# A change to a kernel

A Trainium2 kernel in raw Bass. Each change is traced through the code before it is run; then its result is given, and at the end why.

## The inputs

From the reference program:

~~~python
kernel_name = 'mk_xattn_seq_d2_seqx_r8_39a634'
~~~

The reference program's inputs, by name, type and shape:

~~~text
x: float32 [16, 64, 256]
ctx_2048: float32 [16, 64, 256]
mask_BxS2_bf1: bool [16, 64]
L0_xattn_w_qk: float32 [64, 64]
L0_xattn_w_v: float32 [64, 64]
L0_xattn_b_v: float32 [64]
L0_xattn_w_t: float32 [64, 64]
L0_xattn_b_t: float32 [64]
L1_xattn_ln1_w: float32 [256]
L1_xattn_ln1_b: float32 [256]
L1_xattn_q_w: float32 [256, 256]
L1_xattn_q_b: float32 [256]
L1_xattn_k_w: float32 [256, 256]
L1_xattn_k_b: float32 [256]
L1_xattn_v_w: float32 [256, 256]
L1_xattn_v_b: float32 [256]
L1_xattn_cproj_w: float32 [256, 256]
L1_xattn_cproj_b: float32 [256]
L1_xattn_ln2_w: float32 [256]
L1_xattn_ln2_b: float32 [256]
L1_xattn_fc_w: float32 [256, 1024]
L1_xattn_fc_b: float32 [1024]
L1_xattn_proj_w: float32 [1024, 256]
L1_xattn_proj_b: float32 [256]
~~~

## The kernel

This version passes the check below. Parts that the changes do not touch are left out, as marked.

~~~python
from contextlib import ExitStack
import concourse.bass as bass
from concourse import mybir
F32 = mybir.dt.float32
F32R = mybir.dt.float32r
U8 = mybir.dt.uint8
BF16 = mybir.dt.bfloat16
ALU = mybir.AluOpType
ACT = mybir.ActivationFunctionType
AX = mybir.AxisListType
P = 128
BANK = 512
EXP_LN_SET = 6
MASKED = -3.3895313892515355e38
LN_EPS = 1e-5
COLSUM_EPS = 1e-7
LN1_W, LN1_B, Q_B, K_B, V_B, LN2_W, LN2_B = range(0, 14, 2)
FC_B = 14
L0_BV, L0_BT = 22, 23
VEC_ROWS = 24
def xattn_two_layers(nc, A, out):
    B, C, D = A["x"].shape
    H = 16
    HD = D // H
    FF = A["L1_xattn_fc_w"].shape[1]
    N = B // 2
    HALVES = 2
    NH = N // HALVES
    TOK = NH * P
    G = D // P
    J = P // (2 * HD)
    HP = G * J
    M = FF // P
    SCALE = float(HD) ** -0.5
    W = BANK
    WPARTS = 2 * G * FF // W
    with ExitStack() as ctx:
        def sb(name, shape, dt=F32):
            return ctx.enter_context(nc.sbuf_tensor(name, shape, dt))
        def sem(name):
            return ctx.enter_context(nc.semaphore(name))
# ... lines 42 to 50 left out
        ones = sb("ones", [P, P])
# ... lines 52 to 59 left out
        wv = sb("wv", [P, G, D])
        wc = sb("wc", [P, G, D])
        wstage = sb("wstage", [P, 2, W])
        wfc = [sb("wfc_hi", [P, G, FF], F32R), sb("wfc_lo", [P, G, FF], F32R)]
        wpj = [sb("wpj_hi", [P, M, D], F32R), sb("wpj_lo", [P, M, D], F32R)]
        cproj_b = sb("cproj_b", [P, D])
        proj_b = sb("proj_b", [P, D])
        mask8 = sb("mask8", [P, N, C], U8)
        maskrow = sb("maskrow", [P, N, C], BF16)
        is_row = sb("is_row", [P, 2])
        select = sb("select", [P, 2, C], BF16)
        rows = sb("rows", [P, N, D])
        ys = sb("ys", [P, N, D])
# ... lines 73 to 82 left out
        csln = sb("csln", [P, D])
        csinv = sb("csinv", [P, D])
        mixn = sb("mixn", [P, D])
        rin = sb("rin", [P, 2, D])
        rout = sb("rout", [P, D])
        stats = sb("stats", [P, 2, 6])
        mv = sb("mv", [P, 2, 2])
        vareps = sb("vareps", [P, 2, 1])
        rstd = sb("rstd", [P, 2, 1])
        shift = sb("shift", [P, 2, 1])
        xn = sb("xn", [P, 2, D])
        x1T = sb("x1T", [P, G, TOK])
        queries = sb("queries", [P, G, N * P])
        probs = sb("probs", [P, 2, G * BANK])
        smax = sb("smax", [P, H])
        psums = sb("psums", [P, 2, H])
        pinv = sb("pinv", [P, 2, H])
        prT = sb("prT", [P, HP, P])
        hdT = sb("hdT", [P, G, P])
        hn = sb("hn", [P, 2, D])
        hidf = sb("hidf", [P, G, P])
        hidT = [sb("hidT_hi", [P, G, N * P], F32R), sb("hidT_lo", [P, G, N * P], F32R)]
        act_ff = ys[:, 0:4, :].rearrange("p (k a) d -> p k (a d)", k=2)
        ff = [sb("ff_hi", [P, M, TOK], F32R), sb("ff_lo", [P, M, TOK], F32R)]
        psum = ctx.enter_context(nc.psum_tensor("psum", [P, 8, BANK], F32))
        PROJ0, ENERGY, MIX, WTX, TURN, FILL = 0, 1, 3, 5, 6, 7
        MLP_BANKS = [4, 5, 4, 5]
        SETUP_WT, SETUP_GRAM, SETUP_WTV, SETUP_VEC0, SETUP_WTBV, SETUP_VEC = 6, 5, 3, 4, 4, 6
        PROBST, HEADS = 4, 6
# ... lines 112 to 115 left out
        w_loaded = {k: sem("w_loaded_" + k) for k in ("k", "v", "q", "c", "cb", "pb", "mask")}
        part_loaded = [sem("part_loaded0"), sem("part_loaded1")]
        diag_zeroed, ones_ready, ident_ready, zeros_ready = map(sem, ("diag_zeroed", "ones_ready", "ident_ready",
                                                                      "zeros_ready"))
        vec0_turned, vec0_ready, vec_turned, vec_ready, wt_turned, wt_ready = map(sem, (
            "vec0_turned", "vec0_ready", "vec_turned", "vec_ready", "wt_turned", "wt_ready"))
        bv_ready, gram_made, gram_ready, wtv_made, wtv_ready, wtbv_made, wtbv_ready = map(sem, (
            "bv_ready", "gram_made", "gram_ready", "wtv_made", "wtv_ready", "wtbv_made", "wtbv_ready"))
        mask_ready, mask_zeroed, is_row_ready, select_ready, parity_ready, keys_b_ready, stored = map(sem, (
            "mask_ready", "mask_zeroed", "is_row_ready", "select_ready", "parity_ready", "keys_b_ready",
                                                                   "stored"))
        S = {k: sem(k) for k in (
            "part_hi part_lo ctx_turned ctx_ready keys_made keys_ready values_made values_ready "
            "proj_made proj_ready energy_made energy_max energy_exp rowsum_inv scaled_u mixed wtx_made colsum_ln "
            "colsum_inv mix_normed relu_in relu_out x1_ready x1_stats x1_meanvar x1_vareps x1_rstd x1_normed x1_turned "
            "x1t_ready queries_made queries_ready x1_plus_bias scores_made scores_max scores_shifted "
            "probs_exp probs_sum probs_inv probs_ready probs_turned probst_ready heads_made heads_ready attn_made "
            "hidden_ready hid_stats hid_meanvar hid_vareps hid_rstd hid_shift hid_normed hid_turned hidf_ready hid_hi hid_lo "
            "hid_plus_bias fc_made gelu_ready ff_hi ff_lo mlp_made out_ready").split()}
        def wait(eng, name, count):
            if count > 0:
                eng.wait_ge(S[name], count)
        def bank(n):
            return psum[:, n, :]
        def halfbank(n, k):
            return psum[:, n, k * D:(k + 1) * D]
        def col(i):
            return vec[:, i:i + 1]
        def pairs(t, a, b):
            return t[2 * a:2 * b].rearrange("(n e) c m -> (e c) n m", e=2)
        LOADS = [(0, 1), (1, NH), (NH, N)]
        def landed(eng, sems, n):
            for (a, b), s in zip(LOADS, sems):
                if a <= n < b:
                    eng.wait_ge(s, 16)
        def part(c):
            if c < WPARTS // 2:
                g, b = c * W // FF, c % (FF // W)
                return wstage[:, c % 2, :], wfc[0][:, g, b * W:(b + 1) * W], wfc[1][:, g, b * W:(b + 1) * W]
            m = (c - WPARTS // 2) * (W // D)
            return (wstage[:, c % 2, :].rearrange("p (m n) -> p m n", n=D), wpj[0][:, m:m + W // D, :],
                    wpj[1][:, m:m + W // D, :])
        HEAD_HALVES = [slice(0, H // 2), slice(H // 2, H)]
        scores_ps = psum[:, 0:J, 0:G * P]
        probsT_ps = psum[:, PROBST:PROBST + 2, :].rearrange("p a (b t) -> p (a b) t", t=P)
        AT = N + 1
        STEPS = range(-1, AT + N + 3)
        UNITS = [(kind, h, i) for h in range(HALVES) for kind in ("ctx", "keys", "values") for i in range(2)]
        FILL_E = {0: 1}
        FILL_A = {-1: 0, 1: 3, 2: 5, 4: 6, 6: 7, AT + 2: 11}
        FILL_B = {0: 2, 1: 4, N - 1: 8}
        FILL_C = {N: 9, AT: 10}
        UNITS_BEFORE = [9, 11]
        WARM_UP = 6
        SPLIT = {1: 0, 2: 1, 3: 2, 4: 3, 5: 4, 6: 5, 7: 6, AT + 5: 7}
        MLP = {AT + 6.6: [("fc", 0), ("fc", 1)], AT + 7: [("fc", 2)], AT + 7.3: [("fc", 3)],
               AT + 7.6: [("fc", 4), ("fc", 5)], AT + 8: [("fc", 6)], AT + 8.3: [("fc", 7)], AT + 8.6: [("pj", 0)],
               AT + 9: [("pj", 1)], AT + 10: [("pj", 2)], AT + 10.6: [("pj", 3)]}
        def queries_bank(h, g):
            return FILL if g == 1 else (PROJ0, TURN)[h]
        def units(at, t):
            return [UNITS[at[t]]] if t in at else []
        block = ctx.enter_context(nc.Block())
        def load_vec(eng, layer, name, at, done):
            v = A[f"L{layer}_xattn_" + name]
            if layer == 0:
                dst = vec0_rows[at - L0_BV:at - L0_BV + 1, :].rearrange("r (e c) -> r e c", e=2)
                src = v.rearrange("(r o c) -> r o c", r=1, o=1).broadcast_to([1, 2, C])
            else:
                dst, src = vec_rows[at:at + v.shape[0] // P, :], v.rearrange("(r p) -> r p", p=P)
            eng.dma_start(dst, src).then_inc(done, 16)
        def load_twice(eng, name, w, done):
            src = A["L0_xattn_" + name].rearrange("(o c) m -> o c m", o=1).broadcast_to([2, C, C])
            eng.dma_start(w[:], src).then_inc(done, 16)
        def load_weight(eng, name, w, s):
            eng.dma_start(w[:], A["L1_xattn_" + name].rearrange("(g p) n -> p g n", p=P)).then_inc(w_loaded[s], 16)
        def load_pairs(eng, name, dst, sems, i):
            a, b = LOADS[i]
            eng.dma_start(dst[:, a:b, :], pairs(A[name], a, b)).then_inc(sems[i], 16)
        @block.sync
        def _(sp):
# ... lines 197 to 219 left out
            for n in range(N):
                wait(sp, "out_ready", n + 1)
                sp.dma_start(pairs(out, n, n + 1), rows[:, n:n + 1, :]).then_inc(stored, 16)
            sp.wait_ge(stored, N * 16)
        @block.gpsimd
        def _(pool):
            pool.memset(ones[:], 1.0).then_inc(ones_ready, 1)
            pool.wait_ge(ones_ready, 1)
            pool.affine_select(out=ident[:], in_=ones[:], compare_op=ALU.is_equal, fill=0.0, base=0,
                               pattern=[[-1, P]], channel_multiplier=1).then_inc(ident_ready, 1)
            load_vec(pool, 0, "b_v", L0_BV, vec0_loaded)
            load_vec(pool, 0, "b_t", L0_BT, vec0_loaded)
            pool.memset(half_power[:], -0.5).then_inc(zeros_ready, 1)
            pool.memset(uext[:], 1.0).then_inc(zeros_ready, 1)
            pool.memset(vals[:], 0.0).then_inc(zeros_ready, 1)
            pool.memset(mask8[:], 0).then_inc(mask_zeroed, 1)
            pool.wait_ge(mask_zeroed, 1)
            for j in range(J):
                pool.dma_start(mask8[32 * j:32 * j + 2, :, :], A["mask_BxS2_bf1"].rearrange(
                    "(n e) k -> e n k", e=2)).then_inc(w_loaded["mask"], 16)
            pool.wait_ge(zeros_ready, 3)
            def inverse_std(name, n):
                wait(pool, name + "_meanvar", n + 1)
                pool.tensor_scalar(vareps[:, n % 2, :], mv[:, n % 2, 1:2], LN_EPS, 1.0, ALU.add,
                                   ALU.mult).then_inc(S[name + "_vareps"], 1)
                wait(pool, name + "_vareps", n + 1)
                wait(pool, name + "_normed", n - 1)
                pool.tensor_tensor(rstd[:, n % 2, :], vareps[:, n % 2, :], half_power[:], ALU.pow).then_inc(S[name + "_rstd"], 1)
            def hidden_norm(n):
                inverse_std("hid", n)
                wait(pool, "hid_rstd", n + 1)
                pool.tensor_scalar(shift[:, n % 2, :], mv[:, n % 2, 0:1], rstd[:, n % 2, :], -1.0, ALU.mult,
                                   ALU.mult).then_inc(S["hid_shift"], 1)
            def low_part(c):
                wait(pool, "part_hi", c + 1)
                src, hi, lo = part(c)
                pool.tensor_tensor(lo, src, hi.bitcast(F32), ALU.subtract).then_inc(S["part_lo"], 1)
            def residual(n):
                wait(pool, "relu_out", n + 1)
                pool.tensor_tensor(rows[:, n, :], rows[:, n, :], rout[:], ALU.add).then_inc(S["x1_ready"], 1)
            def x1_plus_bias(n):
                if n == 0:
                    pool.wait_ge(w_loaded["cb"], 16)
                    pool.wait_ge(w_loaded["pb"], 16)
                wait(pool, "x1_normed", n + 1)
                pool.tensor_tensor(rows[:, n, :], rows[:, n, :], cproj_b[:], ALU.add).then_inc(S["x1_plus_bias"], 1)
            for t in STEPS:
                n = t
                if 0 <= n < N:
                    for e in range(2):
                        wait(pool, "rowsum_inv", 2 * n + e + 1)
                        wait(pool, "mixed", 2 * (n - 2) + e + 1)
                        for j in range(2):
                            pool.tensor_scalar(us[:, n % 2, e, j, :], uext[:, n % 2, j, e * C:e * C + P],
                                               rinv[:, n % 2, e, j:j + 1], 1.0, ALU.mult,
                                               ALU.mult).then_inc(S["scaled_u"], 1)
                if 0 <= t - 2 < N - 1:
                    residual(t - 2)
                if t == 0:
                    for name, w, s in (("cproj_b", cproj_b, "cb"), ("proj_b", proj_b, "pb")):
                        src = A["L1_xattn_" + name].rearrange("(o d) -> o d", o=1).broadcast_to([P, D])
                        pool.dma_start(w[:], src).then_inc(w_loaded[s], 16)
                if 0 <= t - 3 < N - 3:
                    inverse_std("x1", t - 3)
# ... lines 284 to 294 left out
                if 0 <= n < N:
                    wait(pool, "hid_hi", n + 1)
                    cols = slice(n * P, (n + 1) * P)
                    pool.tensor_tensor(hidT[1][:, :, cols], hidf[:], hidT[0][:, :, cols].bitcast(F32),
                                       ALU.subtract).then_inc(S["hid_lo"], 1)
                if 0 <= t - AT - 2 < N - 1:
                    hidden_norm(t - AT - 2)
                n = t - AT + 1
                if 0 <= n < N:
                    for i, k in enumerate(HEAD_HALVES):
                        wait(pool, "probs_inv", 2 * n + i + 1)
                        half = probs[:, n % 2, i * BANK:(i + 1) * BANK].rearrange("p (h k) -> p h k", k=C)
                        pool.tensor_tensor(half, half, pinv[:, n % 2, k].unsqueeze(2).broadcast_to([P, H // 2, C]),
                                           ALU.mult).then_inc(S["probs_ready"], 1)
                if t == N:
                    for n in range(N - 3, N):
                        x1_plus_bias(n)
                n = t - AT - 2
                if 0 <= n < N:
                    wait(pool, "hid_normed", n + 1)
                    pool.tensor_tensor(rows[:, n, :], rows[:, n, :], proj_b[:], ALU.add).then_inc(S["hid_plus_bias"], 1)
                if t > N and t in SPLIT:
                    low_part(SPLIT[t])
        def gelu(act, h, unit):
            k = M * h + unit[1]
            wait(act, "fc_made", k + 1)
            wait(act, "ff_lo", k - 1)
            act.activation(act_ff[:, k % 2, :], bank(k % 4), ACT.Gelu_apprx_tanh,
                           bias=col(FC_B + unit[1])).then_inc(S["gelu_ready"], 1)
        @block.scalar
        def _(act):
            load_twice(act, "w_qk", wqk, wqk_loaded)
            load_pairs(act, "ctx_2048", ys, y_loaded, 0)
            load_pairs(act, "ctx_2048", ys, y_loaded, 1)
            def identity(dst, src, bias, scale, done):
                act.activation(dst, src, ACT.Identity, bias=bias, scale=scale).then_inc(S[done], 1)
            def fill(unit):
                kind, h, i = unit
# ... lines 333 to 337 left out
                if kind == "keys":
                    wait(act, "keys_made", 2 * h + i + 1)
                    if h == i == 0:
                        act.wait_ge(keys_b_ready, G)
                    for a in range(2):
                        identity(keys[:, i, a, h * TOK:(h + 1) * TOK], bank(FILL), keys_b[:, i, a:a + 1],
# ... lines 344 to 354 left out
            def energy_exp(n, e):
                wait(act, "energy_max", 2 * n + e + 1)
                wait(act, "mixed", 2 * (n - 2) + e + 1)
                for j in range(2):
                    act.activation(att[:, n % 2, e, j, :], halfbank(ENERGY + e, j), ACT.Exp,
                                   bias=nmax[:, n % 2, e, j:j + 1],
                                   accum_out=rsum[:, n % 2, e, j:j + 1]).then_inc(S["energy_exp"], 1)
            act.add_instruction(mybir.InstLoadActFuncSet(name=nc.get_next_instruction_name(),
                                                         act_func_set_id=EXP_LN_SET, ins=[], outs=[]))
            def mlp_units(at):
                for u in MLP.get(at, []):
                    if u[0] == "fc":
                        gelu(act, 0, u)
            def relu(n):
                wait(act, "relu_in", n + 1)
                wait(act, "x1_ready", n)
                if n == 0:
                    act.wait_ge(vec0_ready, 1)
                act.activation(rout[:], rin[:, n % 2, :], ACT.Relu, bias=col(L0_BT)).then_inc(S["relu_out"], 1)
            def norm_weight(n):
                wait(act, "x1_turned", n + 1)
                wait(act, "queries_made", G * (n // NH))
                if n == 0:
                    act.wait_ge(vec_ready, 1)
                for g in range(G):
                    identity(x1T[:, g, (n % NH) * P:(n % NH + 1) * P], psum[:, TURN, g * P:(g + 1) * P],
                             col(LN1_B + g), col(LN1_W + g), "x1t_ready")
            def queries_bias(h, g):
                wait(act, "queries_made", G * h + g + 1)
                identity(queries[:, g, h * TOK:(h + 1) * TOK], bank(queries_bank(h, g)), col(Q_B + g), 1.0,
                         "queries_ready")
            for t in STEPS:
# ... lines 387 to 399 left out
                if 0 <= n < N:
                    wait(act, "mixed", 2 * n + 2)
                    for e in range(2):
                        act.activation(csln[e * C:(e + 1) * C, :],
                                       psum[(1 - e) * C:(2 - e) * C, MIX + n % 2, e * D:(e + 1) * D], ACT.Ln,
                                       bias=COLSUM_EPS).then_inc(S["colsum_ln"], 1)
                    wait(act, "colsum_ln", 2 * n + 2)
                    wait(act, "mix_normed", 2 * n)
                    act.activation(csinv[:], csln[:], ACT.Exp, scale=-1.0).then_inc(S["colsum_inv"], 1)
                for u in units(FILL_B, t):
                    fill(u)
# ... lines 411 to 421 left out
                    norm_weight(N - 3)
                if t == AT:
                    queries_bias(1, 0)
                n = t - AT - 1
                if 0 <= n < N:
                    wait(act, "heads_made", n + 1)
                    for g in range(G):
                        identity(hdT[:, g, :], psum[:, HEADS, g * P:(g + 1) * P], col(V_B + g), 1.0, "heads_ready")
                mlp_units(t)
                n = t - AT - 3
                if 0 <= n < N:
                    wait(act, "hid_turned", n + 1)
                    wait(act, "hid_lo", n)
                    for g in range(G):
                        identity(hidf[:, g, :], psum[:, FILL, g * P:(g + 1) * P], col(LN2_B + g), col(LN2_W + g),
                                 "hidf_ready")
                    wait(act, "hidf_ready", 2 * n + 2)
                    act.copy(hidT[0][:, :, n * P:(n + 1) * P], hidf[:]).then_inc(S["hid_hi"], 1)
                n = t - AT + 1
                if 0 <= n < N:
                    for i in range(2):
                        wait(act, "scores_shifted", 2 * n + i + 1)
                        half = probs[:, n % 2, i * BANK:(i + 1) * BANK]
                        act.activation(half, half, ACT.Exp, scale=SCALE).then_inc(S["probs_exp"], 1)
                mlp_units(t + 0.3)
                n = t - AT
                if 0 <= n < N:
                    wait(act, "probs_turned", n + 1)
                    for k in range(2):
                        half = prT[:, k * HP // 2:(k + 1) * HP // 2, :]
                        act.copy(half.rearrange("p a t -> p (a t)"), bank(PROBST + k)).then_inc(S["probst_ready"], 1)
                if t == AT:
                    queries_bias(1, 1)
                n = t - AT - 2
                if 0 <= n < N:
                    wait(act, "hid_shift", n + 1)
                    wait(act, "hid_turned", n - 1)
                    act.activation(hn[:, n % 2, :], rows[:, n, :], ACT.Identity, bias=shift[:, n % 2, :],
                                   scale=rstd[:, n % 2, :]).then_inc(S["hid_normed"], 1)
                mlp_units(t + 0.6)
            for m in range(M):
                gelu(act, 1, ("fc", m))
        @block.vector
        def _(dve):
            for w in (wtT, gram, wtvT):
                ins = dve.memset(w[:], 0.0)
            ins.then_inc(diag_zeroed, 1)
            dve.wait_ge(ident_ready, 1)
            dve.tensor_reduce(parity[:], ident[:].rearrange("p (j a d) -> p a j d", a=2, d=HD), AX.XY,
                              ALU.add).then_inc(parity_ready, 1)
            dve.tensor_reduce(is_row[:], ident[:].rearrange("p (j r) -> p r j", r=32)[:, 0:2, :], AX.X,
                              ALU.add).then_inc(is_row_ready, 1)
            dve.wait_ge(is_row_ready, 1)
            dve.tensor_copy(select[:], is_row[:].unsqueeze(2).broadcast_to([P, 2, C])).then_inc(select_ready, 1)
            dve.wait_ge(diag_zeroed, 1)
            def diagonal(dst, b, done):
                for e in range(2):
                    r = slice(e * C, (e + 1) * C)
                    dve.tensor_copy(dst[r, r], psum[r, b, 0:C]).then_inc(done, 1)
            dve.wait_ge(wt_turned, 1)
            diagonal(wtT, SETUP_WT, wt_ready)
            dve.wait_ge(gram_made, 1)
            diagonal(gram, SETUP_GRAM, gram_ready)
            dve.wait_ge(vec0_turned, 1)
            dve.tensor_copy(vec[:, L0_BV:VEC_ROWS], psum[:, SETUP_VEC0, 0:VEC_ROWS - L0_BV]).then_inc(vec0_ready, 1)
            dve.wait_ge(wtv_made, 1)
            diagonal(wtvT, SETUP_WTV, wtv_ready)
            dve.wait_ge(vec0_ready, 1)
            dve.tensor_scalar(bv_cols[:], ones[:], col(L0_BV), None, ALU.mult).then_inc(bv_ready, 1)
            def mean_var(name, n):
                dve.bn_stats(stats[:, n % 2, :], rows[:, n, :]).then_inc(S[name + "_stats"], 1)
                wait(dve, name + "_stats", n + 1)
                dve.bn_aggr(mv[:, n % 2, :], stats[:, n % 2, :]).then_inc(S[name + "_meanvar"], 1)
            def x1_mean_var(n):
                wait(dve, "x1_ready", n + 1)
                mean_var("x1", n)
            def rowsum_inv(n, e):
                wait(dve, "energy_exp", 2 * (2 * n + e + 1))
                wait(dve, "scaled_u", 4 * (n - 1))
                dve.reciprocal(rinv[:, n % 2, e, :], rsum[:, n % 2, e, :]).then_inc(S["rowsum_inv"], 1)
            def mix_normed(n):
                wait(dve, "colsum_inv", n + 1)
                for e in range(2):
                    dve.tensor_tensor(mixn[e * C:(e + 1) * C, :],
                                      psum[e * C:(e + 1) * C, MIX + n % 2, e * D:(e + 1) * D],
                                      csinv[e * C:(e + 1) * C, :], ALU.mult).then_inc(S["mix_normed"], 1)
            def relu_in(n):
                wait(dve, "mix_normed", 2 * n + 2)
                wait(dve, "wtx_made", n + 1)
                wait(dve, "relu_out", n - 1)
                dve.tensor_tensor(rin[:, n % 2, :], halfbank(WTX, 0), mixn[:],
                                  ALU.subtract).then_inc(S["relu_in"], 1)
            def sum_of_probs(n, i):
                wait(dve, "probs_exp", 2 * n + i + 1)
                half = probs[:, n % 2, i * BANK:(i + 1) * BANK].rearrange("p (h k) -> p h k", k=C)
                dve.tensor_reduce(psums[:, n % 2, HEAD_HALVES[i]], half, AX.X, ALU.add).then_inc(S["probs_sum"], 1)
            def inverse_of_sum(n, i):
                wait(dve, "probs_sum", 2 * n + i + 1)
                wait(dve, "probs_ready", 2 * (n - 1))
                dve.reciprocal(pinv[:, n % 2, HEAD_HALVES[i]],
                               psums[:, n % 2, HEAD_HALVES[i]]).then_inc(S["probs_inv"], 1)
            def high_part(c):
                dve.wait_ge(part_loaded[c % 2], 16 * (c // 2 + 1))
                src, hi, lo = part(c)
                dve.tensor_copy(hi, src).then_inc(S["part_hi"], 1)
            def x1_norm(n):
                wait(dve, "x1_rstd", n + 1)
                wait(dve, "x1_turned", n - 1)
                dve.tensor_scalar(xn[:, n % 2, :], rows[:, n, :], mv[:, n % 2, 0:1], rstd[:, n % 2, :], ALU.subtract,
                                  ALU.mult).then_inc(S["x1_normed"], 1)
            def hidden(n):
                wait(dve, "attn_made", n + 1)
                wait(dve, "x1_plus_bias", n + 1)
                dve.tensor_tensor(rows[:, n, :], halfbank(HEADS, 0), rows[:, n, :],
                                  ALU.add).then_inc(S["hidden_ready"], 1)
            def hidden_mean_var(n):
                wait(dve, "hidden_ready", n + 1)
                mean_var("hid", n)
            def split_ff(h, m):
                k = M * h + m
                wait(dve, "gelu_ready", k + 1)
                wait(dve, "mlp_made", NH * h)
                dve.tensor_copy(ff[0][:, m, :], act_ff[:, k % 2, :]).then_inc(S["ff_hi"], 1)
                wait(dve, "ff_hi", k + 1)
                dve.tensor_tensor(ff[1][:, m, :], act_ff[:, k % 2, :], ff[0][:, m, :].bitcast(F32),
                                  ALU.subtract).then_inc(S["ff_lo"], 1)
            def result(h, i):
                n = NH * h + i
                wait(dve, "mlp_made", n + 1)
                wait(dve, "hid_plus_bias", n + 1)
                dve.tensor_tensor(rows[:, n, :], halfbank(MLP_BANKS[i], 0), rows[:, n, :],
                                  ALU.add).then_inc(S["out_ready"], 1)
            def mlp_unit(h, unit):
                (split_ff if unit[0] == "fc" else result)(h, unit[1])
            for t in STEPS:
                n = t
                if 0 <= n < N:
                    for e in range(2):
                        wait(dve, "energy_made", 2 * n + e + 1)
                        wait(dve, "energy_exp", 2 * (2 * (n - 2) + e + 1))
                        dve.tensor_reduce(nmax[:, n % 2, e, :], bank(ENERGY + e).rearrange("p (j m) -> p j m", j=2),
                                          AX.X, ALU.max, negate=True).then_inc(S["energy_max"], 1)
                n = t + 1
                if 0 <= n < N:
                    wait(dve, "proj_made", n + 1)
                    dve.tensor_copy(gx[:, n % 2, :], halfbank(PROJ0, 0)).then_inc(S["proj_ready"], 1)
                    wait(dve, "scaled_u", 4 * (n - 1))
                    if n == 0:
                        dve.wait_ge(wtbv_made, 1)
                        dve.tensor_copy(wtbv[:], psum[:, SETUP_WTBV, 0:P]).then_inc(wtbv_ready, 1)
                        dve.wait_ge(wtbv_ready, 1)
                        dve.wait_ge(zeros_ready, 3)
                    dst = uext[:, n % 2, :, :].rearrange("p j (b c) -> p j b c", b=3)[:, :, 0:3:2, :]
                    dve.tensor_tensor(dst, halfbank(PROJ0, 1).rearrange("p (j b c) -> p j b c", j=2, b=2),
                                      wtbv[:].rearrange("p (b c) -> p b c", b=2).unsqueeze(1)
                                      .broadcast_to([P, 2, 2, C]), ALU.add).then_inc(S["proj_ready"], 1)
                if 0 <= t - 4 < N - 3:
                    x1_norm(t - 4)
# ... lines 580 to 589 left out
                if t == 0:
                    dve.wait_ge(vec_turned, 1)
                    dve.tensor_copy(vec[:, 0:L0_BV], psum[:, SETUP_VEC, 0:L0_BV]).then_inc(vec_ready, 1)
                    dve.wait_ge(parity_ready, 1)
                    dve.wait_ge(vec_ready, 1)
                    for g in range(G):
                        dve.tensor_scalar(keys_b[:, g, :], parity[:], col(K_B + g), None,
                                          ALU.mult).then_inc(keys_b_ready, 1)
                if 0 <= t < N and t in SPLIT:
                    high_part(SPLIT[t])
                if t == 5:
                    dve.wait_ge(w_loaded["mask"], 16 * J)
                    dve.tensor_scalar(maskrow[:], mask8[:], -1.0, -MASKED, ALU.add,
                                      ALU.mult).then_inc(mask_ready, 1)
                if t == N:
                    mix_normed(N - 1)
# ... lines 606 to 608 left out
                if 0 <= n < N:
# ... lines 610 to 619 left out
                    wait(dve, "scores_max", n + 1)
                    wait(dve, "probs_turned", n - 1)
                    for i, k in enumerate(HEAD_HALVES):
                        dve.tensor_tensor(probs[:, s, i * BANK:(i + 1) * BANK].rearrange("p (j i k) -> p j i k", j=2, k=C),
                                          scores_ps[:, 2 * i:2 * i + 2].rearrange("p j (i k) -> p j i k", k=C),
                                          smax[:, k].rearrange("p (j i) -> p j i", j=2).unsqueeze(3)
                                          .broadcast_to([P, 2, H // J, C]),
                                          ALU.subtract).then_inc(S["scores_shifted"], 1)
                    if t == N:
                        x1_norm(N - 1)
                n = t - AT + 1
                if 0 <= n < N:
                    sum_of_probs(n, 0)
                if 0 <= t - AT - 2 < N:
                    hidden_mean_var(t - AT - 2)
                if 0 <= n < N:
                    inverse_of_sum(n, 0)
                    sum_of_probs(n, 1)
                    inverse_of_sum(n, 1)
                for u in MLP.get(t, []):
                    mlp_unit(0, u)
                for u in MLP.get(t + 0.3, []):
                    mlp_unit(0, u)
                if 0 <= t - AT - 1 < N:
                    hidden(t - AT - 1)
# ... lines 645 to 653 left out
        def _(pe):
            def mm(dst, lhsT, rhs, start=True, stop=True):
                return pe.matmul(dst, lhsT, rhs, start=start, stop=stop)
            pe.wait_ge(ones_ready, 1)
# ... lines 658 to 676 left out
            def free_fill(i):
                if i > 0:
                    kind, h, k = UNITS[i - 1]
                    wait(pe, *{"ctx": ("ctx_ready", 2 * h + k + 1), "keys": ("keys_ready", 2 * (2 * h + k + 1)),
                               "values": ("values_ready", 4 * (2 * h + k + 1))}[kind])
            def fill(i):
# ... lines 683 to 694 left out
                if kind == "keys":
                    pe.wait_ge(w_loaded["k"], 16)
                    wait(pe, "ctx_ready", 2 * (h + 1))
                    for c in range(G):
                        ins = mm(bank(FILL), wk[:, c, k * P:(k + 1) * P], ctxT[:, c, :], c == 0, c == G - 1)
                    ins.then_inc(S["keys_made"], 1)
                if kind == "values":
                    pe.wait_ge(w_loaded["v"], 16)
                    for a in range(2):
                        tok = slice((2 * k + a) * P, (2 * k + a + 1) * P)
# ... lines 705 to 707 left out
            def mlp_unit(h, unit):
                kind, i = unit
                if kind == "fc":
                    k = M * h + i
                    if k < 4:
                        wait(pe, "scores_shifted", 2 * N)
                    wait(pe, "gelu_ready", k - 3)
                    wait(pe, "hid_lo", NH * (h + 1))
                    if k == 0:
                        wait(pe, "part_lo", WPARTS)
                    for c in range(G):
                        for a, b in ((0, 0), (0, 1), (1, 0)):
                            ins = mm(bank(k % 4), wfc[a][:, c, i * P:(i + 1) * P],
                                     hidT[b][:, c, h * TOK:(h + 1) * TOK], c == 0 and a + b == 0,
                                     c == G - 1 and (a, b) == (1, 0))
                    ins.then_inc(S["fc_made"], 1)
                else:
                    b0 = MLP_BANKS[i]
                    wait(pe, "probst_ready", 2 * N)
                    wait(pe, "out_ready", NH * h + i - 1)
                    for m in range(M):
                        if i == 0:
                            wait(pe, "ff_lo", M * h + m + 1)
                        for a, b in ((0, 0), (0, 1), (1, 0)):
                            ins = mm(halfbank(b0, 0), ff[a][:, m, i * P:(i + 1) * P], wpj[b][:, m, :],
                                     m == 0 and a + b == 0, m == M - 1 and (a, b) == (1, 0))
                    ins.then_inc(S["mlp_made"], 1)
            def wtx(n):
                wait(pe, "relu_in", n)
                mm(halfbank(WTX, 0), wtT[:], rows[:, n, :]).then_inc(S["wtx_made"], 1)
            def turn_x1(n):
                wait(pe, "x1_normed", n + 1)
                wait(pe, "x1t_ready", 2 * n)
                for g in range(G):
                    ins = pe.transpose(psum[:, TURN, g * P:(g + 1) * P], xn[:, n % 2, g * P:(g + 1) * P], ident[:])
                ins.then_inc(S["x1_turned"], 1)
            def make_queries(h, g):
                if h == 0:
                    pe.wait_ge(w_loaded["q"], 16)
                if g == 1:
                    free_fill(UNITS_BEFORE[h])
                wait(pe, "x1t_ready", 2 * NH * (h + 1))
                if (h, g) == (0, 0):
                    wait(pe, "proj_ready", 2 * N)
                for c in range(G):
                    ins = mm(bank(queries_bank(h, g)), wq[:, c, g * P:(g + 1) * P], x1T[:, c, :], c == 0, c == G - 1)
                ins.then_inc(S["queries_made"], 1)
            for t in STEPS:
# ... lines 756 to 768 left out
                if 0 <= n < N:
# ... lines 770 to 779 left out
                    if n == 0:
                        pe.wait_ge(bv_ready, 1)
                        mm(psum[:, SETUP_WTBV, 0:P], bv_cols[:], wtT[:]).then_inc(wtbv_made, 1)
                if t == 0:
                    pe.wait_ge(vec_loaded, 8 * 16)
# ... lines 785 to 809 left out
                if 0 <= n < N:
                    if n == 0:
                        wait(pe, "energy_exp", 4 * N)
                        wait(pe, "mix_normed", 2 * (N - 1))
                    wait(pe, "queries_ready", G * (n // NH + 1))
                    wait(pe, "keys_ready", 4 * (n // NH + 1))
                    wait(pe, "scores_shifted", 2 * n)
                    if n == 0:
                        pe.wait_ge(select_ready, 1)
                        pe.wait_ge(mask_ready, 1)
                    for j in range(J):
                        r = slice(32 * j, 32 * (j + 1))
# ... lines 822 to 841 left out
                if 0 <= n < N:
                    wait(pe, "probst_ready", 2 * (n + 1))
                    wait(pe, "values_ready", 4 * (n // 2 + 1))
                    wait(pe, "x1t_ready", 2 * N)
                    wait(pe, "hidden_ready", n)
                    wait(pe, "queries_ready", 2 * G)
                    for e in range(2):
                        for g in range(G):
                            for j in range(J):
                                ins = mm(psum[32 * j:32 * (j + 1), HEADS, g * P + e * C:g * P + (e + 1) * C],
                                         vals[:, n, e, g * J + j, :], prT[:, j * G + g, e * C:(e + 1) * C])
                    ins.then_inc(S["heads_made"], 1)
                for u in MLP.get(t, []):
                    mlp_unit(0, u)
                n = t - AT - 3
                if 0 <= n < N:
                    wait(pe, "hid_normed", n + 1)
                    wait(pe, "queries_ready", 2 * G)
                    wait(pe, "values_ready", 4 * 4)
                    wait(pe, "hidf_ready", 2 * n)
                    for g in range(G):
                        ins = pe.transpose(psum[:, FILL, g * P:(g + 1) * P], hn[:, n % 2, g * P:(g + 1) * P], ident[:])
                    ins.then_inc(S["hid_turned"], 1)
                for u in MLP.get(t + 0.3, []):
                    mlp_unit(0, u)
                n = t - AT
                if 0 <= n < N:
                    if n == 0:
                        wait(pe, "relu_in", N)
                    wait(pe, "probst_ready", 2 * n)
                    for i in range(HP):
                        wait(pe, "probs_ready", 2 * n + i // (HP // 2) + 1)
                        ins = pe.transpose(probsT_ps[:, i, :], probs[:, n % 2, i * P:(i + 1) * P], ident[:])
                    ins.then_inc(S["probs_turned"], 1)
                if t == AT:
                    make_queries(1, 1)
                n = t - AT - 1
                if 0 <= n < N:
                    if n == 0:
                        pe.wait_ge(w_loaded["c"], 16)
                    wait(pe, "heads_ready", 2 * (n + 1))
                    for c in range(G):
                        ins = mm(halfbank(HEADS, 0), hdT[:, c, :], wc[:, c, :], c == 0, c == G - 1)
                    ins.then_inc(S["attn_made"], 1)
                for u in MLP.get(t + 0.6, []):
                    mlp_unit(0, u)
            for m in range(M):
# ... lines 889 to 891 left out
_OUT = ((16, 64, 256), "float32")
def kernel(**inputs):
# ... lines 894 to 899 left out
    for name, a in inputs.items():
# ... lines 901 to 904 left out
        aps[name] = nc.dram_tensor(f"in_{name}_dram", a.shape, _mybir.dt.from_np(a.dtype), kind="ExternalInput").ap()
    out = nc.dram_tensor("out_0_dram", _OUT[0], _mybir.dt.from_np(_np.dtype(_OUT[1])), kind="ExternalOutput").ap()
# ... lines 907 to 910 left out
~~~

## The check

Each version is built for the chip and then run in the instruction-level simulator with its race detector on. The run must end, and the outputs must be finite and agree with the reference within bounds. A version can fail by a data race, a semaphore race, a deadlock, NaN or inf, wrong values, a read of memory that it has not written, or a refusal by the build. The simulator fills memory that was never written with NaN and refuses most reads of bytes that still belong to an earlier tile. The race detector takes semaphore waits and drains, with what follows from them, as order. Queue order serves between TensorE's matmuls and transposes, except in the row-tile case below; on another engine it does not order a compute instruction's write after an earlier compute instruction's read, whatever the distance. It also counts as data races, when nothing orders them, two engines on one PSUM bank and 32-partition quadrant, reads included; two matmuls from different row tiles of one tiling mode into one bank and quadrant; and two Pool instructions in which different Q7 cores both read or both write the same 16 partitions, the cores being counted from each operand's start partition. A wait on an engine's compute instruction covers its earlier compute instructions. Most reads of SBUF or PSUM bytes last written under another tensor's name are refused, padding included.

## Change 1, to the kernel above

~~~diff
--- before.py
+++ after.py
@@ -63,6 +63,7 @@
         wfc = [sb("wfc_hi", [P, G, FF], F32R), sb("wfc_lo", [P, G, FF], F32R)]
         wpj = [sb("wpj_hi", [P, M, D], F32R), sb("wpj_lo", [P, M, D], F32R)]
         cproj_b = sb("cproj_b", [P, D])
+        block_ones = sb("block_ones", [P, 2, HD])
         proj_b = sb("proj_b", [P, D])
         mask8 = sb("mask8", [P, N, C], U8)
         maskrow = sb("maskrow", [P, N, C], BF16)
@@ -89,17 +90,16 @@
         mv = sb("mv", [P, 2, 2])
         vareps = sb("vareps", [P, 2, 1])
         rstd = sb("rstd", [P, 2, 1])
-        shift = sb("shift", [P, 2, 1])
         xn = sb("xn", [P, 2, D])
         x1T = sb("x1T", [P, G, TOK])
         queries = sb("queries", [P, G, N * P])
         probs = sb("probs", [P, 2, G * BANK])
         smax = sb("smax", [P, H])
-        psums = sb("psums", [P, 2, H])
-        pinv = sb("pinv", [P, 2, H])
+        sums_ln, sums_inv = csln, csinv
         prT = sb("prT", [P, HP, P])
         hdT = sb("hdT", [P, G, P])
         hn = sb("hn", [P, 2, D])
+        vb_cols = hn[:, 0, :].rearrange("p (g t) -> p g t", g=G)
         hidf = sb("hidf", [P, G, P])
         hidT = [sb("hidT_hi", [P, G, N * P], F32R), sb("hidT_lo", [P, G, N * P], F32R)]
         act_ff = ys[:, 0:4, :].rearrange("p (k a) d -> p k (a d)", k=2)
@@ -121,16 +121,16 @@
             "vec0_turned", "vec0_ready", "vec_turned", "vec_ready", "wt_turned", "wt_ready"))
         bv_ready, gram_made, gram_ready, wtv_made, wtv_ready, wtbv_made, wtbv_ready = map(sem, (
             "bv_ready", "gram_made", "gram_ready", "wtv_made", "wtv_ready", "wtbv_made", "wtbv_ready"))
-        mask_ready, mask_zeroed, is_row_ready, select_ready, parity_ready, keys_b_ready, stored = map(sem, (
-            "mask_ready", "mask_zeroed", "is_row_ready", "select_ready", "parity_ready", "keys_b_ready",
+        block_zeroed, block_ready, vb_cols_ready, vb_made, attn_b_ready, mask_ready, mask_zeroed, is_row_ready, select_ready, parity_ready, keys_b_ready, stored = map(sem, (
+            "block_zeroed", "block_ready", "vb_cols_ready", "vb_made", "attn_b_ready", "mask_ready", "mask_zeroed", "is_row_ready", "select_ready", "parity_ready", "keys_b_ready",
                                                                    "stored"))
         S = {k: sem(k) for k in (
             "part_hi part_lo ctx_turned ctx_ready keys_made keys_ready values_made values_ready "
             "proj_made proj_ready energy_made energy_max energy_exp rowsum_inv scaled_u mixed wtx_made colsum_ln "
             "colsum_inv mix_normed relu_in relu_out x1_ready x1_stats x1_meanvar x1_vareps x1_rstd x1_normed x1_turned "
             "x1t_ready queries_made queries_ready x1_plus_bias scores_made scores_max scores_shifted "
-            "probs_exp probs_sum probs_inv probs_ready probs_turned probst_ready heads_made heads_ready attn_made "
-            "hidden_ready hid_stats hid_meanvar hid_vareps hid_rstd hid_shift hid_normed hid_turned hidf_ready hid_hi hid_lo "
+            "probs_exp probs_turned probst_ready heads_made sums_ln sums_inv heads_ready attn_made "
+            "hidden_ready hid_stats hid_meanvar hid_vareps hid_rstd hid_normed hid_turned hidf_ready hid_hi hid_lo "
             "hid_plus_bias fc_made gelu_ready ff_hi ff_lo mlp_made out_ready").split()}
         def wait(eng, name, count):
             if count > 0:
@@ -232,11 +232,15 @@
             pool.memset(half_power[:], -0.5).then_inc(zeros_ready, 1)
             pool.memset(uext[:], 1.0).then_inc(zeros_ready, 1)
             pool.memset(vals[:], 0.0).then_inc(zeros_ready, 1)
+            pool.memset(block_ones[:], 0.0).then_inc(block_zeroed, 1)
             pool.memset(mask8[:], 0).then_inc(mask_zeroed, 1)
             pool.wait_ge(mask_zeroed, 1)
             for j in range(J):
                 pool.dma_start(mask8[32 * j:32 * j + 2, :, :], A["mask_BxS2_bf1"].rearrange(
                     "(n e) k -> e n k", e=2)).then_inc(w_loaded["mask"], 16)
+            pool.wait_ge(block_zeroed, 1)
+            for b in range(2):
+                pool.memset(block_ones[b * C:(b + 1) * C, b, :], 1.0).then_inc(block_ready, 1)
             pool.wait_ge(zeros_ready, 3)
             def inverse_std(name, n):
                 wait(pool, name + "_meanvar", n + 1)
@@ -248,8 +252,9 @@
             def hidden_norm(n):
                 inverse_std("hid", n)
                 wait(pool, "hid_rstd", n + 1)
-                pool.tensor_scalar(shift[:, n % 2, :], mv[:, n % 2, 0:1], rstd[:, n % 2, :], -1.0, ALU.mult,
-                                   ALU.mult).then_inc(S["hid_shift"], 1)
+                wait(pool, "hid_turned", n - 1)
+                pool.tensor_scalar(hn[:, n % 2, :], rows[:, n, :], mv[:, n % 2, 0:1], rstd[:, n % 2, :], ALU.subtract,
+                                   ALU.mult).then_inc(S["hid_normed"], 1)
             def low_part(c):
                 wait(pool, "part_hi", c + 1)
                 src, hi, lo = part(c)
@@ -259,7 +264,7 @@
                 pool.tensor_tensor(rows[:, n, :], rows[:, n, :], rout[:], ALU.add).then_inc(S["x1_ready"], 1)
             def x1_plus_bias(n):
                 if n == 0:
-                    pool.wait_ge(w_loaded["cb"], 16)
+                    pool.wait_ge(attn_b_ready, 1)
                     pool.wait_ge(w_loaded["pb"], 16)
                 wait(pool, "x1_normed", n + 1)
                 pool.tensor_tensor(rows[:, n, :], rows[:, n, :], cproj_b[:], ALU.add).then_inc(S["x1_plus_bias"], 1)
@@ -299,13 +304,6 @@
                                        ALU.subtract).then_inc(S["hid_lo"], 1)
                 if 0 <= t - AT - 2 < N - 1:
                     hidden_norm(t - AT - 2)
-                n = t - AT + 1
-                if 0 <= n < N:
-                    for i, k in enumerate(HEAD_HALVES):
-                        wait(pool, "probs_inv", 2 * n + i + 1)
-                        half = probs[:, n % 2, i * BANK:(i + 1) * BANK].rearrange("p (h k) -> p h k", k=C)
-                        pool.tensor_tensor(half, half, pinv[:, n % 2, k].unsqueeze(2).broadcast_to([P, H // 2, C]),
-                                           ALU.mult).then_inc(S["probs_ready"], 1)
                 if t == N:
                     for n in range(N - 3, N):
                         x1_plus_bias(n)
@@ -425,8 +423,12 @@
                 n = t - AT - 1
                 if 0 <= n < N:
                     wait(act, "heads_made", n + 1)
-                    for g in range(G):
-                        identity(hdT[:, g, :], psum[:, HEADS, g * P:(g + 1) * P], col(V_B + g), 1.0, "heads_ready")
+                    if n == 0:
+                        wait(act, "mix_normed", 2 * N)
+                    wait(act, "heads_ready", n)
+                    act.activation(sums_ln[:], halfbank(HEADS, 1), ACT.Ln).then_inc(S["sums_ln"], 1)
+                    wait(act, "sums_ln", n + 1)
+                    act.activation(sums_inv[:], sums_ln[:], ACT.Exp, scale=-1.0).then_inc(S["sums_inv"], 1)
                 mlp_units(t)
                 n = t - AT - 3
                 if 0 <= n < N:
@@ -452,12 +454,6 @@
                         act.copy(half.rearrange("p a t -> p (a t)"), bank(PROBST + k)).then_inc(S["probst_ready"], 1)
                 if t == AT:
                     queries_bias(1, 1)
-                n = t - AT - 2
-                if 0 <= n < N:
-                    wait(act, "hid_shift", n + 1)
-                    wait(act, "hid_turned", n - 1)
-                    act.activation(hn[:, n % 2, :], rows[:, n, :], ACT.Identity, bias=shift[:, n % 2, :],
-                                   scale=rstd[:, n % 2, :]).then_inc(S["hid_normed"], 1)
                 mlp_units(t + 0.6)
             for m in range(M):
                 gelu(act, 1, ("fc", m))
@@ -509,17 +505,17 @@
                 wait(dve, "mix_normed", 2 * n + 2)
                 wait(dve, "wtx_made", n + 1)
                 wait(dve, "relu_out", n - 1)
+                if n == 0:
+                    dve.wait_ge(vb_made, 1)
+                    dve.wait_ge(w_loaded["cb"], 16)
+                    dve.tensor_tensor(cproj_b[:], halfbank(WTX, 1), cproj_b[:], ALU.add).then_inc(attn_b_ready, 1)
                 dve.tensor_tensor(rin[:, n % 2, :], halfbank(WTX, 0), mixn[:],
                                   ALU.subtract).then_inc(S["relu_in"], 1)
-            def sum_of_probs(n, i):
-                wait(dve, "probs_exp", 2 * n + i + 1)
-                half = probs[:, n % 2, i * BANK:(i + 1) * BANK].rearrange("p (h k) -> p h k", k=C)
-                dve.tensor_reduce(psums[:, n % 2, HEAD_HALVES[i]], half, AX.X, ALU.add).then_inc(S["probs_sum"], 1)
-            def inverse_of_sum(n, i):
-                wait(dve, "probs_sum", 2 * n + i + 1)
-                wait(dve, "probs_ready", 2 * (n - 1))
-                dve.reciprocal(pinv[:, n % 2, HEAD_HALVES[i]],
-                               psums[:, n % 2, HEAD_HALVES[i]]).then_inc(S["probs_inv"], 1)
+            def heads_normed(n):
+                wait(dve, "sums_inv", n + 1)
+                wait(dve, "attn_made", n)
+                dve.tensor_tensor(hdT[:].rearrange("p g t -> p (g t)"), halfbank(HEADS, 0), sums_inv[:],
+                                  ALU.mult).then_inc(S["heads_ready"], 1)
             def high_part(c):
                 dve.wait_ge(part_loaded[c % 2], 16 * (c // 2 + 1))
                 src, hi, lo = part(c)
@@ -595,6 +591,9 @@
                     for g in range(G):
                         dve.tensor_scalar(keys_b[:, g, :], parity[:], col(K_B + g), None,
                                           ALU.mult).then_inc(keys_b_ready, 1)
+                    for g in range(G):
+                        dve.tensor_scalar(vb_cols[:, g, :], ones[:], col(V_B + g), None,
+                                          ALU.mult).then_inc(vb_cols_ready, 1)
                 if 0 <= t < N and t in SPLIT:
                     high_part(SPLIT[t])
                 if t == 5:
@@ -628,14 +627,10 @@
                     if t == N:
                         x1_norm(N - 1)
                 n = t - AT + 1
-                if 0 <= n < N:
-                    sum_of_probs(n, 0)
+                if 0 <= t - AT - 1 < N:
+                    heads_normed(t - AT - 1)
                 if 0 <= t - AT - 2 < N:
                     hidden_mean_var(t - AT - 2)
-                if 0 <= n < N:
-                    inverse_of_sum(n, 0)
-                    sum_of_probs(n, 1)
-                    inverse_of_sum(n, 1)
                 for u in MLP.get(t, []):
                     mlp_unit(0, u)
                 for u in MLP.get(t + 0.3, []):
@@ -734,6 +729,12 @@
                     ins.then_inc(S["mlp_made"], 1)
             def wtx(n):
                 wait(pe, "relu_in", n)
+                if n == 0:
+                    pe.wait_ge(w_loaded["c"], 16)
+                    pe.wait_ge(vb_cols_ready, G)
+                    for c in range(G):
+                        ins = mm(halfbank(WTX, 1), vb_cols[:, c, :], wc[:, c, :], c == 0, c == G - 1)
+                    ins.then_inc(vb_made, 1)
                 mm(halfbank(WTX, 0), wtT[:], rows[:, n, :]).then_inc(S["wtx_made"], 1)
             def turn_x1(n):
                 wait(pe, "x1_normed", n + 1)
@@ -850,6 +851,11 @@
                             for j in range(J):
                                 ins = mm(psum[32 * j:32 * (j + 1), HEADS, g * P + e * C:g * P + (e + 1) * C],
                                          vals[:, n, e, g * J + j, :], prT[:, j * G + g, e * C:(e + 1) * C])
+                    if n == 0:
+                        pe.wait_ge(block_ready, 2)
+                    for j in range(J):
+                        ins = mm(psum[32 * j:32 * (j + 1), HEADS, D:2 * D], block_ones[:].rearrange("p b d -> p (b d)"),
+                                 prT[:, j * G:(j + 1) * G, :].rearrange("p g t -> p (g t)"))
                     ins.then_inc(S["heads_made"], 1)
                 for u in MLP.get(t, []):
                     mlp_unit(0, u)
@@ -870,16 +876,14 @@
                         wait(pe, "relu_in", N)
                     wait(pe, "probst_ready", 2 * n)
                     for i in range(HP):
-                        wait(pe, "probs_ready", 2 * n + i // (HP // 2) + 1)
+                        wait(pe, "probs_exp", 2 * n + i // (HP // 2) + 1)
                         ins = pe.transpose(probsT_ps[:, i, :], probs[:, n % 2, i * P:(i + 1) * P], ident[:])
                     ins.then_inc(S["probs_turned"], 1)
                 if t == AT:
                     make_queries(1, 1)
                 n = t - AT - 1
                 if 0 <= n < N:
-                    if n == 0:
-                        pe.wait_ge(w_loaded["c"], 16)
-                    wait(pe, "heads_ready", 2 * (n + 1))
+                    wait(pe, "heads_ready", n + 1)
                     for c in range(G):
                         ins = mm(halfbank(HEADS, 0), hdT[:, c, :], wc[:, c, :], c == 0, c == G - 1)
                     ins.then_inc(S["attn_made"], 1)
~~~

### Trace

1. Hunks, in order.
- New `block_ones` [P, 2, HD]; `shift`, `psums`, `pinv` dropped; `sums_ln, sums_inv` alias `csln, csinv`; `vb_cols` is a view of `hn[:, 0, :]`.
- Five new semaphores; `probs_sum/inv/ready` and `hid_shift` go; `sums_ln`, `sums_inv` come.
- Pool: memsets of `block_ones`; `hidden_norm` writes `hn`; `x1_plus_bias` waits `attn_b_ready`; the probs scaling goes.
- ACT: Ln/Exp of `halfbank(HEADS, 1)` replace the `hdT` evacuation; the `hn` activation goes.
- DVE: `cproj_b += halfbank(WTX, 1)` in `relu_in(0)`; `heads_normed` writes `hdT`; `vb_cols` filled at t == 0.
- PE: `vb` matmuls in `wtx(0)` (bank 5); sum matmuls into bank 6 columns D:2D; transposes wait `probs_exp`; `heads_ready` counts n + 1.

2. Numbers: B=16, C=64, D=256, HD=16, N=8, G=2, J=4, HP=8, AT=9; M=8 from `FC_B`=14 to `L0_BV`=22. SBUF grows by 128 bytes and loses 272; semaphores net +3.

3. `block_ones`. The zero memset raises `block_zeroed`, Pool waits for it, then writes partitions 0:64 at b=0 and 64:128 at b=1. Do the two memsets meet the rule about Q7 cores counted from the start partition? They cover disjoint partitions, so no 16 partitions are written by both. Against the zero memset the second is mapped to other cores, and `pool.wait_ge(block_zeroed, 1)` orders that pair. PE waits `block_ready` 2 before first use.

4. Sum matmuls. lhsT is [128, 32], rhs `prT[:, 2j:2j+2, :]` is [128, 256], the output is partitions 32j:32j+32, columns 256:512. Column g·128 + t uses `prT[:, j*G+g, t]`, the index of the heads matmul. Output row (b, d) sums `prT` partitions b·64:(b+1)·64, the keys of one head of the pair. All are column tiles with full K, start and stop set; the Trainium skill, "PSUM — Partial Sum Buffer", states that `first_mm` clears bits and leaves data, so the heads in columns 0:256 survive. `heads_made` stays on the last matmul. The overwrite for n follows `hidden_ready` n, which follows `attn_made` n, `heads_ready` n, `sums_inv` n, hence ACT's Ln read for n−1.

5. Bank 6 between engines. ACT's Ln waits `heads_made` n+1 and `heads_ready` n. DVE's `heads_normed` waits `sums_inv` n+1, behind the Ln. PE's attention matmul waits `heads_ready` n+1; one increment per n gives 1 at n=0, 8 at n=7. `hidden(n)` waits `attn_made` n+1, and the Ln for n+1 lies behind `heads_made` n+2, hence behind `hidden_ready` n+1. One engine at a time holds the bank.

6. Aliases. `csinv` is last read by `mix_normed(7)`; `wait(act, "mix_normed", 16)` at n=0 covers it, and through `colsum_inv` 8 also the last Exp read of `csln`. For later n, `heads_ready` n covers the DVE read of `sums_inv` and the earlier Exp. `hdT` overwrite waits `attn_made` n. Names are unchanged tensors, so no foreign-name read arises.

7. Probs. The transposes for i=0..3 wait `probs_exp` 2n+1, i=4..7 wait 2n+2, matching the two halves. The DVE rewrite of the slot keeps `probs_turned` n−1, which follows `probs_exp` 2(n−1). Values: exp·v divided by the sum, with `vb·wc` moved into `cproj_b`, equals the old form. The sum is at least 1 after the max subtraction, so the Ln is finite. `mm(vb_cols, wc)` gives row t = Σ vb[p]·wc[p, :], the same on every partition.

8. Order around `wtx(0)`. `vb_cols` is written on DVE at t=0 after `vec_ready`, which follows `vec_turned` at PE t==0. The call site of `wtx` is left out; a cycle would need `wtx(0)` ahead of the vec transpose, which the printed lines do not show. Bank 5 is free for the new matmuls on the same terms as the old `wtx(0)` matmul only if the waits precede the call; PE used `gram` results earlier in the left-out set-up. The DVE add waits `wtx_made` 1, `vb_made`, `cb`. PE's `wtx(1)` waits `relu_in` 1, a later DVE instruction, which covers the add. The `cb` DMA is issued by Pool at t=0 after `scaled_u` for n=0, which needs nothing from `relu_in(0)`. The dropped `w_loaded["c"]` wait now stands earlier on PE. `hn` slot 0 is first rewritten long after `vb_made`, through `attn_b_ready` on Pool.

9. `hn` on Pool. The printed call covers n<7; the call for n=7 is left out (the passing code needs `hid_shift` 8, so it exists). The write waits `hid_rstd` n+1 and `hid_turned` n−1, the reader of that slot. `rows[:, n]` is covered by `hid_meanvar`. PE's turn for n−2 needs `hidf_ready` from ACT, which waits `hid_lo` from earlier Pool steps: n−2 turns at t−1, and no cycle forms.

10. Who protects `mv` and `rstd` slots against the next writer? `rstd`: `wait(pool, "hid_normed", n − 1)` remains. `mv[:, n%2]` is written by DVE's `bn_aggr` in `mean_var`, with only `hid_stats` and `hidden_ready` waits. Before the change, Pool read `mv` for n−2 in `hidden_norm` at t−2 and, for n up to 6, scaled probs later in that step; `probs_ready` covered it and reached DVE through `attn_made`. That Pool increment is removed.

11. Does another chain carry Pool's read of `mv` for n−2 to `bn_aggr(n)`? `bn_aggr(n)` runs at t = AT+2+n, after `heads_normed(n+1)`, which follows `heads_made` n+2 at PE step t. PE at step t−1 turns index t−1−AT−3 = n−2 after `wait(pe, "hid_normed", n − 1)`, the increment of Pool's read for n−2. For n=2: PE waits `hid_normed` 1 at t=12, makes heads 3 at t=13, ACT and DVE follow, then `bn_aggr(2)`. For n=7 there is no `heads_normed(8)`, but `hidden_ready` 8 follows `attn_made` 8 at t=17, after the wait for `hid_normed` 6 earlier in that step. That wait also covers the `vareps` read. For n=0,1 the x1 readers: `x1_normed` 8 precedes `x1t_ready` 16, which PE awaits before heads. The suspicion closes.

12. Step order at t: PE heads, ACT Ln/Exp, DVE `heads_normed`, PE attention, DVE `hidden`. Ahead of `heads_normed` on DVE stand the score ops, which need PE scores, made ahead of the heads in the same step, and `probs_turned` n−1 from an earlier step. ACT's `prT` copy waits `probs_turned` n+1, issued after heads n−1 on PE. From AT+6.6 the Gelu set alternates with Ln/Exp; the Trainium skill, "ScalarE: Activation LUTs", says the back end inserts the needed loads. Pool `tensor_scalar` has SBUF operands only, both pointers fp32.

13. No printed line gives a certain fault. The riskiest accesses are the `mv` rewrite, closed by `wait(pe, "hid_normed", n + 1)`, and the bank 5 add, closed by `relu_in`. Remaining risk lies in the left-out placement of `wtx(0)` and `hidden_norm(7)`, and in Ln/Exp accuracy. The forecast is a pass.

Verdict before the run: it passes the check (chance of passing: 70 in 100).

### Result

The version failed with a data race.

~~~text
RaceCondition: Serialization hazard (Pool instruction with Q7 core 0 writing SBUF partitions 64-79 then Pool instruction with Q7 core 4 writing SBUF partitions 64-79): the earlier instruction is Pool instruction #20 and engine Pool is only synchronized with Pool instructions through #14 when the current instruction issues; two Q7 cores both reading, or both writing, the same 16 SBUF partitions at the same time can corrupt data and hang the Pool engine (seen on trn2 hardware). Make the Pool engine wait for the earlier instruction's completion before it issues the current one.
Earlier instruction:
I-120 :  PL Memset out=[dt.float32@block_ones_set+2064:[[32, 64], [1, 16]]] mode=Const constant=1065353216  update:S[block_ready]++1
Current instruction:
I-123 :  PL TensorScalarPtr wait:S[rowsum_inv]>=1 out=[dt.float32@us_set:[[1024, 128], [1, 128]]] in=[dt.float32@uext_set:[[768, 128], [1, 128]], dt.float32@rinv_set:[[8, 128], [1, 1]], 1] op0=AluOpType.mult reverse0=False op1=AluOpType.mult reverse1=False apply_transpose=False is_tensor_scalar_addr=False is_scalar_tensor_tensor=False is_tensor_tensor_scan=False negate_second_output=False  update:S[scaled_u]++1
~~~

## Trying a fix

Step 3 of the trace compares the block memsets with each other and with the zero memset, but not with what follows. The message sets `I-120`, Pool instruction #20, against `I-123`. `I-120` is the memset at `b=1`: its operand starts at partition 64, so Q7 core 0 writes 64-79. `I-123` is the first `us` `tensor_scalar`: its operand starts at partition 0, so core 4 writes 64-79. Pool is synchronized only through #14. `pool.wait_ge(block_zeroed, 1)` precedes both block memsets, `zeros_ready` comes from earlier memsets, and `rowsum_inv` does not follow `block_ready`; only PE waits for that. The added memset on `block_ones[64:128]` set this off. Pool must wait for `block_ready` 2 before its next compute instruction. Right after the loop covers every later one; the other printed Pool compute operands start at partition 0.

~~~diff
--- before.py
+++ after.py
@@ -242,4 +242,5 @@
             for b in range(2):
                 pool.memset(block_ones[b * C:(b + 1) * C, b, :], 1.0).then_inc(block_ready, 1)
+            pool.wait_ge(block_ready, 2)
             pool.wait_ge(zeros_ready, 3)
             def inverse_std(name, n):
~~~

Both block memsets finish before Pool issues `I-123`, so core 0 and core 4 can no longer write partitions 64-79 together. The semaphore `block_ready` receives exactly two increments, both from Pool instructions issued before the wait, so no deadlock arises, and PE's later wait for 2 still holds. No space is added. The remaining risk is a fault that this early stop hid, likely around the left-out placement of `wtx(0)` or `hidden_norm(7)`; the printed chains for bank 6, `mv` and `hn` hold. Chance of passing: 83 in 100.

The patched version passed the check.

The pass confirms that `pool.wait_ge(block_ready, 2)` orders the offset memset before the `us` writes, and that the check finds nothing else in the rest of change 1; the patched version was not run on a chip. The patch cures the fault and keeps all of the change. It gives up the overlap of the memset at `b=1` with the next Pool compute instruction, which the rule forbids; the memset at `b=0`, whose cores match those of the `us` write, is held only because it comes earlier. The same wait directly before the first `us` `tensor_scalar` would also serve.

## Why change 1 failed

Two Pool instructions in which different Q7 cores both write the same 16 partitions need a wait or an explicit drain between them, whatever tensors they touch. The rule comes from the check, with cores counted from each operand's start partition. The Trainium skill, "GPSIMD Engine Reference", agrees that consecutive Pool instructions are no barrier between cores.

Before the change no such wait was needed here: the printed Pool memsets ahead of the `us` write start at partition 0, so each group of 16 partitions kept its core.

The trace in hindsight. Step 3 raised the right rule and stopped one instruction short. After the twin and the zero memset it closed on "PE waits `block_ready` 2 before first use", as if only users of `block_ones` mattered, though the rule goes by partitions. The next Pool compute instruction, the `us` write over all 128 partitions, is printed.

Step 13's "No printed line gives a certain fault" is therefore false. Step 2's "semaphores net +3" holds: +5 named, +2 and −4 in `S`. Its 128 bytes hold too, but by the printed shapes its 272 is false: `shift`, `psums` and `pinv` take 8 + 128 + 128 = 264 bytes per partition, a slip that does not bear on the fault. The trace named no second fault, and the patched version showed none.

To carry over. When a change adds or moves a Pool compute instruction, or takes away a wait between two of them, count the Q7 cores from each operand's start partition and compare it with the Pool compute instructions both before and after it, whatever tensor they touch; a start other than that of its neighbours is the sign to look for. Where different cores both read or both write the same 16 partitions, a wait or an explicit drain must cover the earlier instruction before Pool issues the later one.
